# A change to a kernel

A Trainium2 kernel in Tile for eight cores. Each change is traced through the code before it is run; then its result is given, and at the end why.

## The inputs

From the reference program:

~~~python
kernel_name = 'mk_sandwich_d1_jaxref_r8_fd0450'
~~~

The reference program's inputs, by name, type and shape, before any split over the cores:

~~~text
L0_attn_hidden_states: bfloat16 [2, 512, 512]
L0_attn_in_proj_w: bfloat16 [18560, 512]
L0_attn_conv_w: bfloat16 [10240, 1, 4]
L0_attn_conv_b: bfloat16 [10240]
L0_attn_dt_bias: bfloat16 [128]
L0_attn_D: bfloat16 [128]
L0_attn_norm_w: bfloat16 [8192]
L0_attn_out_proj_w: bfloat16 [512, 8192]
L0_ffn_w1: bfloat16 [1376, 512]
L0_ffn_w3: bfloat16 [1376, 512]
L0_ffn_w2: bfloat16 [512, 1376]
L0_ffn_lora_A1: bfloat16 [16, 512]
L0_ffn_lora_B1: bfloat16 [1376, 16]
L0_ffn_lora_A3: bfloat16 [16, 512]
L0_ffn_lora_B3: bfloat16 [1376, 16]
L0_ffn_lora_A2: bfloat16 [16, 1376]
L0_ffn_lora_B2: bfloat16 [512, 16]
~~~

## The kernel

This version passes the check below.

~~~python
import concourse.bass as bass
from concourse import mybir
from concourse.kernels.custom_comms.mesh import tile_mesh_allgather_device, tile_mesh_alltoall_device
BF = mybir.dt.bfloat16
F32 = mybir.dt.float32
I32 = mybir.dt.int32
ALU = mybir.AluOpType
ACT = mybir.ActivationFunctionType
ALL8 = ("core_a", "core_b", "hbm")
GROUPS = [list(range(8))]
EPS = 1e-5
def input_shard_spec():
    return {
        "L0_attn_dt_bias": (ALL8,),
        "L0_attn_D": (ALL8,),
        "L0_attn_norm_w": (ALL8,),
        "L0_attn_out_proj_w": (None, ALL8),
    }
def kernel(tc, ins, outs):
    body(tc, ins, outs)
def body(tc, ins, outs):
    nc = tc.nc
    V, S, G, PE, SP = nc.vector, nc.scalar, nc.gpsimd, nc.tensor, nc.sync
    hs = ins["L0_attn_hidden_states"].rearrange("b s d -> (b s) d")
    win = ins["L0_attn_in_proj_w"]
    convw = ins["L0_attn_conv_w"].rearrange("c o k -> c (o k)")
    convb = ins["L0_attn_conv_b"]
    wo = ins["L0_attn_out_proj_w"]
    w1, w3, w2 = ins["L0_ffn_w1"], ins["L0_ffn_w3"], ins["L0_ffn_w2"]
    out = outs[0].rearrange("b s d -> (b s) d")
    with tc.sbuf_pool(name="con", bufs=1) as con, tc.sbuf_pool(name="wk", bufs=2) as wk, \
            tc.psum_pool(name="ps", bufs=1) as ps:
        phases = [[], [], [], []]
        def order(i, es):
            for e in es:
                tc.add_manual_dep(i.ins, e.ins.name, mybir.DependencyInfo(mybir.DependencyClass.NoSync, mybir.DependencyReason.DATA), reason="table order")
        def act_pre():
            i = S.preload_act_table_set("natural_log_exp_and_others")
            order(i, phases[1])
            return i
        def act(ph, *a, **k):
            i = S.activation(*a, **k)
            if ph == 2 and not phases[2]:
                phases[2].append(None)
                phases[2][0] = act_pre()
            if ph > 0:
                pass
            order(i, phases[ph - 1] if ph > 0 else [])
            if ph == 2:
                order(i, phases[2][:1])
            phases[ph].append(i)
            return i
        def bank(shape, dt=F32):
            return ps.tile(shape, dt, name="bk", tag="bk", bufs=8)
        def h2k(shape, dt=BF, name="h2"):
            return wk.tile(shape, dt, name=name, tag="h2", bufs=8)
        tc_region = tc.manual_schedule()
        tc_region.__enter__()
        xr = con.tile([128, 8, 512], BF, name="xr", tag="xr")
        hs_t = hs.rearrange("(t p) d -> p t d", p=128)
        for i in range(4):
            (SP if i % 2 == 0 else S).dma_start(out=xr[:, i, :], in_=hs_t[:, i, :])
        pid_sp = SP.partition_id()
        S.preload_act_table_set("natural_log_exp_and_others")
        dd = con.tile([128, 16], BF, name="dd")
        nw = con.tile([128, 8], BF, name="nw")
        with nc.allow_non_contiguous_dma(reason="small params"):
            S.dma_start(out=dd[:], in_=ins["L0_attn_D"][:].unsqueeze(0).to_broadcast([128, 16]))
            S.dma_start(out=nw[:], in_=ins["L0_attn_norm_w"].rearrange("(k p) -> p k", p=128))
        ident = con.tile([128, 128], BF, name="ident")
        tri = con.tile([128, 128], BF, name="tri")
        tri32 = con.tile([128, 128], F32, name="tri32")
        trigt = con.tile([128, 128], BF, name="trigt")
        ones32 = con.tile([128, 128], F32, name="ones32")
        iot = con.tile([128, 128], I32, name="iot")
        V.memset(ident[:], 1.0)
        V.memset(tri[:], 1.0)
        V.memset(trigt[:], 1.0)
        V.memset(ones32[:], 1.0)
        eps_t = con.tile([128, 1], F32, name="eps_t")
        V.memset(eps_t[:], EPS)
        nh = con.tile([128, 1], F32, name="nh")
        V.memset(nh[:], -0.5)
        G.affine_select(out=ident[:], in_=ident[:], pattern=[[-1, 128]], compare_op=ALU.is_equal, fill=0.0, base=0, channel_multiplier=1)
        G.affine_select(out=tri[:], in_=tri[:], pattern=[[1, 128]], compare_op=ALU.is_ge, fill=0.0, base=0, channel_multiplier=-1)
        G.affine_select(out=trigt[:], in_=trigt[:], pattern=[[-1, 128]], compare_op=ALU.is_ge, fill=0.0, base=-1, channel_multiplier=1)
        G.iota(iot[:], pattern=[[1, 128]], base=1, channel_multiplier=0)
        V.tensor_copy(tri32[:], tri[:])
        pid_g = G.partition_id()
        pid_v = V.partition_id()
        aneg = con.tile([128, 16], F32, name="aneg")
        V.tensor_scalar(aneg[:], iot[:, bass.ds(pid_v * 16, 16)], -1.0, None, op0=ALU.mult)
        wdt = con.tile([128, 4, 16], BF, name="wdt")
        wbc = con.tile([128, 2, 4, 128], BF, name="wbc")
        wx = con.tile([128, 2, 4, 512], BF, name="wx", tag="wx")
        wg = con.tile([128, 2, 4, 512], BF, name="wg", tag="wg")
        woT = con.tile([128, 8, 512], BF, name="woT")
        w1T = con.tile([128, 4, 1376], BF, name="w1T")
        w3T = con.tile([128, 4, 1376], BF, name="w3T")
        w2T = con.tile([128, 11, 512], BF, name="w2T")
        a1s = con.tile([128, 4, 16], BF, name="a1s")
        a3s = con.tile([128, 4, 16], BF, name="a3s")
        a2s = con.tile([128, 11, 16], BF, name="a2s")
        cw = con.tile([128, 10, 4], BF, name="cw")
        cb = con.tile([128, 10], BF, name="cb")
        dtb = con.tile([128, 16], BF, name="dtb")
        bcat = con.tile([128, 11, 32], BF, name="bcat")
        b2s = con.tile([128, 4, 16], BF, name="b2s")
        x_own = [con.tile([64, 512], BF, name="x_own%d" % b) for b in range(2)]
        TR = SP.dma_start_transpose
        with nc.allow_non_contiguous_dma(reason="small params"):
            G.dma_start(out=cw[:, 0:8, :], in_=convw[bass.ds(pid_g * 1024, 1024), :].rearrange("(c p) k -> p c k", p=128))
            G.dma_start(out=cw[:, 8, :], in_=convw[bass.ds(pid_g * 128 + 8192, 128), :])
            G.dma_start(out=cw[:, 9, :], in_=convw[bass.ds(pid_g * 128 + 9216, 128), :])
            G.dma_start(out=cb[:, 0:8], in_=convb[bass.ds(pid_g * 1024, 1024)].rearrange("(c p) -> p c", p=128))
            G.dma_start(out=cb[:, 8:9], in_=convb[bass.ds(pid_g * 128 + 8192, 128)].unsqueeze(1))
            G.dma_start(out=cb[:, 9:10], in_=convb[bass.ds(pid_g * 128 + 9216, 128)].unsqueeze(1))
            TR(out=wdt[:], in_=win[bass.ds(pid_sp * 16 + 18432, 16), :])
            SP.dma_start(out=dtb[:], in_=ins["L0_attn_dt_bias"][:].unsqueeze(0).to_broadcast([128, 16]))
            TR(out=wbc[:, 0], in_=win[bass.ds(pid_sp * 128 + 16384, 128), :])
            TR(out=wbc[:, 1], in_=win[bass.ds(pid_sp * 128 + 17408, 128), :])
            for i in range(2):
                TR(out=wx[:, i], in_=win[bass.ds(pid_sp * 1024 + 8192 + 512 * i, 512), :])
            SP.dma_start(out=xr[:, 4:8, :], in_=hs_t[:, 4:8, :])
            for i in range(2):
                TR(out=wg[:, i], in_=win[bass.ds(pid_sp * 1024 + 512 * i, 512), :])
            TR(out=woT[:], in_=wo[:])
            TR(out=w1T[:], in_=w1[:])
            TR(out=w3T[:], in_=w3[:])
            TR(out=w2T[:, 0:10, :], in_=w2[:, 0:1280])
            TR(out=w2T[:, 10:11, :], in_=w2[:, 1248:1376])
            TR(out=a1s[:], in_=ins["L0_ffn_lora_A1"][:])
            TR(out=a3s[:], in_=ins["L0_ffn_lora_A3"][:])
            TR(out=a2s[:, 0:10, :], in_=ins["L0_ffn_lora_A2"][:, 0:1280])
            TR(out=a2s[:, 10:11, :], in_=ins["L0_ffn_lora_A2"][:, 1248:1376])
            for o, nm in ((0, "L0_ffn_lora_B1"), (16, "L0_ffn_lora_B3")):
                SP.dma_start(out=bcat[:, 0:10, o:o + 16], in_=ins[nm][0:1280, :].rearrange("(j p) r -> p j r", p=128))
                SP.dma_start(out=bcat[:, 10, o:o + 16], in_=ins[nm][1248:1376, :])
            SP.dma_start(out=b2s[:], in_=ins["L0_ffn_lora_B2"].rearrange("(j p) r -> p j r", p=128))
            for b in range(2):
                for c in range(4):
                    SP.dma_start(out=x_own[b][16 * c:16 * c + 16, :], in_=hs[bass.ds(pid_sp * 16 + (b * 512 + c * 128), 16), :])
        hT = con.tile([128, 4, 1024], BF, name="hT")
        def ln_apply(t, m, r):
            xn = h2k([128, 512], name="xn")
            V.tensor_scalar(xn[:], xr[:, t, :], m, r, op0=ALU.subtract, op1=ALU.mult)
            pt = bank([128, 4, 128], BF)
            for k in range(4):
                PE.transpose(pt[:, k, :], xn[:, k * 128:(k + 1) * 128], ident[:])
            S.copy(hT[:, :, t * 128:(t + 1) * 128], pt[:])
        def ln_pair(i):
            mv = wk.tile([128, 2, 2], F32, name="mvp")
            for j in range(2):
                st = wk.tile([128, 6], F32, name="st")
                V.bn_stats(st[:], xr[:, 2 * i + j, :])
                V.bn_aggr(mv[:, j, :], st[:])
            rs = wk.tile([128, 2], F32, name="rsp")
            if i < 2:
                act(0, rs[:], mv[:, :, 1], ACT.Ln, bias=eps_t[:])
                act(0, rs[:], rs[:], ACT.Exp, scale=-0.5)
            else:
                V.tensor_scalar(rs[:], mv[:, :, 1], EPS, None, op0=ALU.add)
                G.tensor_tensor(rs[:], rs[:], nh[:].to_broadcast([128, 2]), op=ALU.pow)
            for j in range(2):
                ln_apply(2 * i + j, mv[:, j, 0:1], rs[:, j:j + 1])
        def ln_pair_act(i):
            mv = wk.tile([128, 2, 2], F32, name="mva", bufs=1)
            nm = wk.tile([128, 2], F32, name="nma", bufs=1)
            for j in range(2):
                jk = h2k([128, 512], name="jk")
                S.activation(jk[:], xr[:, 2 * i + j, :], ACT.Identity, accum_out=mv[:, 0, j:j + 1])
            V.tensor_scalar(nm[:], mv[:, 0, :], 1.0 / 512.0, None, op0=ALU.mult)
            V.tensor_scalar(mv[:, 0, :], nm[:], -1.0, None, op0=ALU.mult)
            for j in range(2):
                jk = h2k([128, 512], name="jk")
                S.activation(jk[:], xr[:, 2 * i + j, :], ACT.Square, bias=mv[:, 0, j:j + 1], accum_out=mv[:, 1, j:j + 1])
            rs = wk.tile([128, 2], F32, name="rsp")
            act(0, rs[:], mv[:, 1, :], ACT.Ln, bias=eps_t[:], scale=1.0 / 512.0)
            act(0, rs[:], rs[:], ACT.Exp, scale=-0.5)
            for j in range(2):
                ln_apply(2 * i + j, nm[:, j:j + 1], rs[:, j:j + 1])
        dt = con.tile([128, 8, 16], F32, name="dt")
        dA = con.tile([128, 8, 16], F32, name="dA")
        ee = con.tile([128, 3, 8, 16], F32, name="ee")
        def dt_a(b):
            bs = slice(b * 4, b * 4 + 4)
            pdt = bank([128, 4, 16])
            for t in range(4):
                for k in range(4):
                    PE.matmul(pdt[:, t, :], lhsT=hT[:, k, (b * 4 + t) * 128:(b * 4 + t + 1) * 128], rhs=wdt[:, k, :], start=(k == 0), stop=(k == 3))
            z = wk.tile([128, 4, 16], F32, name="z")
            V.tensor_tensor(z[:], pdt[:], dtb[:].unsqueeze(1).to_broadcast([128, 4, 16]), op=ALU.add)
            az = wk.tile([128, 4, 16], F32, name="az")
            V.scalar_tensor_tensor(az[:], z[:], -1.0, z[:], op0=ALU.mult, op1=ALU.max)
            act(2 * b, az[:], az[:], ACT.Exp, scale=-1.0)
            act(2 * b, az[:], az[:], ACT.Ln, bias=1.0)
            V.scalar_tensor_tensor(dt[:, bs], z[:], 0.0, az[:], op0=ALU.max, op1=ALU.add)
            V.tensor_scalar(dt[:, bs], dt[:, bs], 0.001, 100.0, op0=ALU.max, op1=ALU.min)
            V.tensor_tensor(dA[:, bs], dt[:, bs], aneg[:].unsqueeze(1).to_broadcast([128, 4, 16]), op=ALU.mult)
        def dt_b(b):
            bs = slice(b * 4, b * 4 + 4)
            pcs = bank([128, 2, 64])
            dAf = dA[:, bs].rearrange("p t h -> p (t h)")
            PE.matmul(pcs[:, 0, :], lhsT=tri32[:], rhs=dAf, start=True, stop=True)
            PE.matmul(pcs[:, 1, :], lhsT=ones32[:], rhs=dAf, start=True, stop=True)
            cs = wk.tile([128, 2, 64], F32, name="cs")
            V.tensor_copy(cs[:], pcs[:])
            act(2 * b, ee[:, 0:2, bs], cs[:].rearrange("p a (t h) -> p a t h", h=16), ACT.Exp)
            dif = wk.tile([128, 4, 16], F32, name="dif")
            V.tensor_tensor(dif[:].rearrange("p t h -> p (t h)"), cs[:, 1, :], cs[:, 0, :], op=ALU.subtract)
            act(2 * b, ee[:, 2, bs], dif[:], ACT.Exp)
            V.tensor_tensor(ee[:, 2, bs], ee[:, 2, bs], dt[:, bs], op=ALU.mult)
        Rt, Lt = {}, {}
        def rmat(t, eng):
            for q in range(2):
                R = wk.tile([128, 8, 128], BF, name="R", bufs=3)
                Rt[t, q] = R
                if eng is V:
                    for h in range(8):
                        V.tensor_scalar(R[:, h, :], tri[:], dA[:, t, q * 8 + h:q * 8 + h + 1], None, op0=ALU.mult)
                else:
                    G.tensor_tensor(R[:], tri[:].unsqueeze(1).to_broadcast([128, 8, 128]),
                                    dA[:, t, q * 8:q * 8 + 8].unsqueeze(2).to_broadcast([128, 8, 128]), op=ALU.mult)
        def seg(t, q):
            if q == 0:
                Lt[t] = wk.tile([128, 16, 128], BF, name="L", bufs=7)
            pg = bank([128, 4, 128])
            PE.matmul(pg[:].rearrange("p h l -> p (h l)"), lhsT=trigt[:], rhs=Rt[t, q // 2][:, (q % 2) * 4:(q % 2) * 4 + 4, :], start=True, stop=True)
            act(2 * (t // 4), Lt[t][:, q * 4:q * 4 + 4, :], pg[:], ACT.Exp)
        NP = 8
        Pb = [con.tile([128, 516], BF, name="P%d" % i) for i in range(NP)]
        pctr = [0]
        Pof, accbc, axs = {}, {}, {}
        dg = con.tile([128, 8, 3, 128], BF, name="dg")
        def make_dg():
            for ct in range(8):
                G.tensor_tensor(dg[:, ct], ident[:].unsqueeze(1).to_broadcast([128, 3, 128]),
                                cw[:, ct, 0:3].unsqueeze(2).to_broadcast([128, 3, 128]), op=ALU.mult)
        def proj(b, ct):
            pp = bank([128, 512])
            for k in range(4):
                w = wbc[:, ct - 8, k, :] if ct >= 8 else wx[:, ct // 4, k, (ct % 4) * 128:(ct % 4 + 1) * 128]
                PE.matmul(pp[:], lhsT=w, rhs=hT[:, k, b * 512:(b + 1) * 512], start=(k == 0), stop=(k == 3))
            P = Pb[pctr[0] % NP]
            pctr[0] += 1
            S.copy(P[:, 4:516], pp[:])
            Pof[b, ct] = P
            if ct < 8:
                a = wk.tile([128, 512], BF, name="ax", bufs=6)
                V.tensor_scalar(a[:], P[:, 4:516], cwf[:, ct, 3:4], cbf[:, ct:ct + 1], op0=ALU.mult, op1=ALU.add)
                axs[b, ct] = a
        def convbc(b, ct):
            P = Pof[b, ct]
            if ct == 8:
                accbc[b] = wk.tile([128, 2, 512], BF, name="accbc", bufs=1)
            a = accbc[b][:, ct - 8, :]
            V.tensor_scalar(a, P[:, 4:516], cwf[:, ct, 3:4], cbf[:, ct:ct + 1], op0=ALU.mult, op1=ALU.add)
            for k in range(3):
                tm = wk.tile([128, 512], BF, name="tm", bufs=1)
                V.tensor_scalar(tm[:], P[:, 1 + k:513 + k], cwf[:, ct, k:k + 1], None, op0=ALU.mult)
                V.tensor_tensor(a, a, tm[:], op=ALU.add)
        bcT, btok, xtok, sg = {}, {}, {}, {}
        def bc_silu(b):
            bcT[b] = wk.tile([128, 2, 512], BF, name="bcT")
            btok[b] = wk.tile([128, 4, 128], BF, name="btok")
            act(2 * b + 1, bcT[b][:], accbc[b][:], ACT.Silu)
            pt = bank([128, 4, 128], BF)
            for t in range(4):
                PE.transpose(pt[:, t, :], bcT[b][:, 0, t * 128:(t + 1) * 128], ident[:])
            V.tensor_copy(btok[b][:], pt[:])
        def xT(b, ct):
            if ct == 0:
                xtok[b] = con.tile([128, 4, 1024], BF, name="xtok%d" % b, tag=("xtok", "wx")[b])
            pt = bank([128, 4, 128])
            P = Pof[b, ct]
            for t in range(4):
                for k in range(3):
                    PE.matmul(pt[:, t, :], lhsT=P[:, 1 + k + t * 128:129 + k + t * 128], rhs=dg[:, ct, k, :], start=(k == 0), stop=False)
                PE.matmul(pt[:, t, :], lhsT=axs[b, ct][:, t * 128:(t + 1) * 128], rhs=ident[:], start=False, stop=True)
            act(2 * b + 1, xtok[b][:, :, ct * 128:(ct + 1) * 128], pt[:], ACT.Silu)
        def gate(t, j):
            if j == 0:
                sg[t] = wk.tile([128, 1024], BF, name="sg", bufs=4)
            pp = bank([128, 512])
            for k in range(4):
                PE.matmul(pp[:], lhsT=hT[:, k, t * 128:(t + 1) * 128], rhs=wg[:, j, k, :], start=(k == 0), stop=(k == 3))
            act(2 * (t // 4) + 1, sg[t][:, j * 512:(j + 1) * 512], pp[:], ACT.Silu)
        DI = con.tile([128, 16, 128], BF, name="DI")
        def make_di():
            G.tensor_tensor(DI[:], ident[:].unsqueeze(1).to_broadcast([128, 16, 128]),
                            dd[:].unsqueeze(2).to_broadcast([128, 16, 128]), op=ALU.mult)
        xd, xw, tm2, prev, ygs, ygTs, sss = {}, {}, {}, {}, {}, {}, {}
        def s1(b, c):
            t = b * 4 + c
            tk = slice(c * 128, (c + 1) * 128)
            pcb = bank([128, 128])
            PE.matmul(pcb[:], lhsT=bcT[b][:, 0, tk], rhs=bcT[b][:, 1, tk], start=True, stop=True)
            cbm = wk.tile([128, 128], BF, name="cbm")
            V.tensor_tensor(cbm[:], pcb[:], tri[:], op=ALU.mult)
            V.tensor_tensor(Lt[t][:], Lt[t][:], cbm[:].unsqueeze(1).to_broadcast([128, 16, 128]), op=ALU.mult)
            xt = xtok[b][:, c, :].rearrange("p (h d) -> p h d", d=64)
            if c < 3:
                xw[t] = h2k([128, 16, 64], name="xw")
                G.tensor_tensor(xw[t][:], xt, ee[:, 2, t, :].unsqueeze(2).to_broadcast([128, 16, 64]), op=ALU.mult)
            xd[t] = h2k([128, 16, 64], name="xd")
            G.tensor_tensor(xd[t][:], xt, dt[:, t, :].unsqueeze(2).to_broadcast([128, 16, 64]), op=ALU.mult)
        def stt(b, c):
            t = b * 4 + c
            np_ = wk.tile([128, 1024], BF, name="prev", bufs=3)
            if c > 0:
                tm2 = h2k([128, 16, 64], name="tm2")
                G.tensor_tensor(tm2[:], prev[t - 1][:].rearrange("p (h d) -> p h d", d=64),
                                ee[:, 1, t, :].unsqueeze(2).to_broadcast([128, 16, 64]), op=ALU.mult)
                tm2f = tm2[:].rearrange("p h d -> p (h d)")
            xwf = xw[t][:].rearrange("p h d -> p (h d)")
            for j in range(2):
                sl = slice(j * 512, (j + 1) * 512)
                pst = bank([128, 512])
                PE.matmul(pst[:], lhsT=btok[b][:, c, :], rhs=xwf[:, sl], start=True, stop=True)
                if c == 0:
                    S.copy(np_[:, sl], pst[:])
                else:
                    V.tensor_tensor(np_[:, sl], pst[:], tm2f[:, sl], op=ALU.add)
            prev[t] = np_
        pys, pos = {}, {}
        def s2(b, c):
            t = b * 4 + c
            tk = slice(c * 128, (c + 1) * 128)
            for j in range(2):
                if c > 0:
                    po = bank([128, 512])
                    PE.matmul(po[:], lhsT=bcT[b][:, 1, tk], rhs=prev[t - 1][:, j * 512:(j + 1) * 512], start=True, stop=True)
                    pos[t, j] = po
            for j in range(2):
                py = bank([128, 512])
                for i in range(8):
                    h = j * 8 + i
                    o = py[:, i * 64:(i + 1) * 64]
                    PE.matmul(o, lhsT=DI[:, h, :], rhs=xtok[b][:, c, h * 64:(h + 1) * 64], start=True, stop=False)
                    PE.matmul(o, lhsT=Lt[t][:, h, :], rhs=xd[t][:, h, :], start=False, stop=True)
                pys[t, j] = py
        def s3(b, c):
            t = b * 4 + c
            yg = h2k([128, 1024], name="yg")
            ygs[t] = yg
            t1 = h2k([128, 16, 64], name="t1") if c > 0 else None
            for j in range(2):
                if c > 0:
                    V.tensor_tensor(t1[:, j * 8:j * 8 + 8, :], pos[t, j][:].rearrange("p (h d) -> p h d", d=64),
                                    ee[:, 0, t, j * 8:j * 8 + 8].unsqueeze(2).to_broadcast([128, 8, 64]), op=ALU.mult)
            for j in range(2):
                sl = slice(j * 512, (j + 1) * 512)
                if c > 0:
                    V.tensor_tensor(yg[:, sl], pys[t, j][:], t1[:, j * 8:j * 8 + 8, :].rearrange("p h d -> p (h d)"), op=ALU.add)
                else:
                    V.tensor_tensor(yg[:, sl], pys[t, j][:], sg[t][:, sl], op=ALU.mult)
            if c > 0:
                V.tensor_tensor(yg[:], yg[:], sg[t][:], op=ALU.mult)
        def s4(b, c):
            t = b * 4 + c
            yg = ygs[t]
            pt = bank([128, 8, 128], BF)
            for k in range(8):
                PE.transpose(pt[:, k, :], yg[:, k * 128:(k + 1) * 128], ident[:])
            ygT = h2k([128, 8, 128], name="ygT")
            ygTs[t] = ygT
            S.copy(ygT[:], pt[:])
            sq = h2k([128, 1024], name="sq")
            ss = wk.tile([128, 1], F32, name="ss")
            S.activation(sq[:], yg[:], ACT.Square, accum_out=ss[:])
            r1 = wk.tile([128, 1], F32, name="r1", bufs=3)
            sss[t] = r1
            V.tensor_scalar(r1[:], ss[:], 1.0 / 1024.0, EPS, op0=ALU.mult, op1=ALU.add)
            G.tensor_tensor(r1[:], r1[:], nh[:], op=ALU.pow)
        def s5(b, c):
            t = b * 4 + c
            pout = bank([128, 512])
            for k in range(8):
                PE.matmul(pout[:], lhsT=ygTs[t][:, k, :], rhs=woT[:, k, :], start=(k == 0), stop=(k == 7))
            part = wk.tile([128, 512], BF, name="part", bufs=2)
            S.activation(part[:], pout[:], ACT.Copy, scale=sss[t][:, 0:1])
            cc.remote_dma_broadcast_einops(recv[:, t, :], part[:], remote_sem=cc.sems[2 * b + c // 3], rearrange="R (S p) f -> S (R p) f")
        selw = con.tile([128, 112], BF, name="selw")
        V.memset(selw[:], 0.0)
        aT = con.tile([128, 2, 4, 128], BF, name="aT")
        vvs = [con.tile([128, 64], BF, name="vv%d" % b) for b in range(2)]
        bT = con.tile([128, 1408], BF, name="bT")
        b2T = con.tile([128, 512], BF, name="b2T")
        def prep0():
            G.memset(aT[:], 0.0)
            for v_ in vvs:
                G.memset(v_[:], 0.0)
            G.memset(bT[:], 0.0)
            G.memset(b2T[:], 0.0)
        def prep1():
            for k in range(8):
                V.tensor_scalar(woT[:, k, :], woT[:, k, :], nwf[:, k:k + 1], None, op0=ALU.mult)
        def prep2():
            V.tensor_copy(aT[:, 0, :, 0:16], a1s[:])
            V.tensor_copy(aT[:, 1, :, 16:32], a3s[:])
            for j0 in range(0, 11, 6):
                n = min(6, 11 - j0)
                pt = bank([32, 6, 128], BF)
                for j in range(n):
                    PE.transpose(pt[:, j, :], bcat[:, j0 + j, :], ident[:])
                V.tensor_scalar(bT[0:32, j0 * 128:(j0 + n) * 128], pt[:, 0:n, :].rearrange("p j c -> p (j c)"), 2.0, None, op0=ALU.mult)
            pt = bank([16, 4, 128], BF)
            for j in range(4):
                PE.transpose(pt[:, j, :], b2s[:, j, :], ident[:])
            V.tensor_scalar(b2T[0:16, :], pt[:].rearrange("p j c -> p (j c)"), 2.0, None, op0=ALU.mult)
        F = {}
        def rstd_small(src):
            st = wk.tile([64, 6], F32, name="st6")
            V.bn_stats(st[:], src)
            mv = wk.tile([64, 2], F32, name="mv6")
            V.bn_aggr(mv[:], st[:])
            rs = wk.tile([64, 1], F32, name="rs6")
            V.tensor_scalar(rs[:], mv[:, 1:2], EPS, None, op0=ALU.add)
            G.tensor_tensor(rs[:], rs[:], nh[0:64], op=ALU.pow)
            return mv, rs
        def f0(b):
            po = bank([64, 512])
            cc.wait_inc(cc.sems[2 * b], 48, acquire=[recv[:, 4 * b:4 * b + 3, :]])
            for c in range(4):
                if c == 3:
                    cc.wait_inc(cc.sems[2 * b + 1], 16, acquire=[recv[:, 4 * b + 3, :]])
                PE.matmul(po[:], lhsT=selw[:, 48 - 16 * c:112 - 16 * c], rhs=recv[:, 4 * b + c, :], start=(c == 0), stop=(c == 3))
            mv, rs = rstd_small(po[:])
            mr = wk.tile([64, 1], F32, name="mr")
            V.tensor_scalar(mr[:], mv[:, 0:1], rs[:, 0:1], None, op0=ALU.mult)
            xs = wk.tile([64, 512], F32, name="x1")
            V.scalar_tensor_tensor(xs[:], po[:], rs[:, 0:1], x_own[b][:], op0=ALU.mult, op1=ALU.add)
            mv, rs = rstd_small(xs[:])
            hn = h2k([64, 512], name="hn")
            V.tensor_scalar(hn[:], xs[:], mv[:, 0:1], rs[:, 0:1], op0=ALU.subtract, op1=ALU.mult)
            F[b, 'x1'], F[b, 'hn'], F[b, 'mr'] = xs, hn, mr
        def f1(b):
            pt = bank([128, 4, 64], BF)
            for k in range(4):
                PE.transpose(pt[:, k, :], F[b, 'hn'][:, k * 128:(k + 1) * 128], ident[0:64, 0:64])
            h2T = wk.tile([128, 4, 64], BF, name="h2T")
            V.tensor_copy(h2T[:], pt[:])
            V.tensor_scalar(F[b, 'x1'][:], F[b, 'x1'][:], F[b, 'mr'][:, 0:1], None, op0=ALU.subtract)
            pu = bank([128, 2, 64])
            for m in range(2):
                for k in range(4):
                    PE.matmul(pu[:, m, :], lhsT=aT[:, m, k, :], rhs=h2T[:, k, :], start=(k == 0), stop=(k == 3))
            u = wk.tile([128, 2, 64], BF, name="u")
            V.tensor_copy(u[:], pu[:])
            F[b, 'h2T'], F[b, 'u'] = h2T, u
        def f2(b, i):
            j0 = i * 4
            n = min(4, 11 - j0)
            h2T, u = F[b, 'h2T'], F[b, 'u']
            if i == 0:
                F[b, 'g'] = h2k([128, 11, 64], name="g")
            g = F[b, 'g']
            pf = bank([128, 2, 4, 64])
            for m, wT in ((0, w1T), (1, w3T)):
                for j in range(j0, j0 + n):
                    c0 = min(j * 128, 1248)
                    o = pf[:, m, j - j0, :]
                    for k in range(4):
                        PE.matmul(o, lhsT=wT[:, k, c0:c0 + 128], rhs=h2T[:, k, :], start=(m == 0 and j == j0 and k == 0), stop=False)
                for j in range(j0, j0 + n):
                    PE.matmul(pf[:, m, j - j0, :], lhsT=bT[:, j * 128:(j + 1) * 128], rhs=u[:, m, :], start=False, stop=(m == 1 and j == j0 + n - 1))
            sl = wk.tile([128, 4, 64], BF, name="sl")
            act(3, sl[:, 0:n, :], pf[:, 0, 0:n, :], ACT.Silu)
            V.tensor_tensor(g[:, j0:j0 + n, :], pf[:, 1, 0:n, :], sl[:, 0:n, :], op=ALU.mult)
            if i == 2:
                V.memset(g[0:32, 10, :], 0.0)
        def f3(b):
            g = F[b, 'g']
            pf2 = bank([64, 512])
            for j in range(8):
                PE.matmul(pf2[:], lhsT=g[:, j, :], rhs=w2T[:, j, :], start=(j == 0), stop=False)
            pv = bank([16, 64])
            for j in range(11):
                PE.matmul(pv[:], lhsT=a2s[:, j, :], rhs=g[:, j, :], start=(j == 0), stop=(j == 10))
            vv = vvs[b]
            V.tensor_copy(vv[0:16, :], pv[:])
            for j in range(8, 11):
                PE.matmul(pf2[:], lhsT=g[:, j, :], rhs=w2T[:, j, :], start=False, stop=False)
            PE.matmul(pf2[:], lhsT=vv[:], rhs=b2T[:], start=False, stop=True)
            F[b, 'pf2'] = pf2
        def f4(b):
            pf2 = F[b, 'pf2']
            mv, rs = rstd_small(pf2[:])
            ln2 = h2k([64, 512], F32, name="ln2")
            V.tensor_scalar(ln2[:], pf2[:], mv[:, 0:1], rs[:, 0:1], op0=ALU.subtract, op1=ALU.mult)
            fin = h2k([64, 512], name="fin")
            V.tensor_tensor(fin[:], ln2[:], F[b, 'x1'][:], op=ALU.add)
            cc.remote_dma_broadcast_einops(every[b * 512:(b + 1) * 512, :].rearrange("(c r p) f -> c r p f", c=4, r=8), fin[:],
                                           remote_sem=cc.sems[4 + b], repeat="R (c p) f -> S c R p f", sizes={"c": 4, "p": 16})
        def f5(b):
            cc.wait_inc(cc.sems[4 + b], 16, acquire=[every[b * 512:(b + 1) * 512, :]])
            SP.dma_start(out=out[b * 512:(b + 1) * 512, :], in_=every[b * 512:(b + 1) * 512, :])
        cwf = con.tile([128, 10, 4], F32, name="cwf")
        cbf = con.tile([128, 10], F32, name="cbf")
        nwf = con.tile([128, 8], F32, name="nwf")
        for p_ in Pb:
            V.memset(p_[:, 0:4], 0.0)
        warm = h2k([128, 512], name="warm")
        G.memset(warm[:], 0.0)
        wps = bank([128, 512])
        for i in range(10):
            PE.matmul(wps[:], lhsT=warm[:, 0:128], rhs=warm[:], start=(i == 0), stop=(i == 9))
        ln_pair(0)
        ln_pair(1)
        V.tensor_copy(cwf[:], cw[:])
        V.tensor_copy(cbf[:], cb[:])
        dt_a(0)
        make_dg()
        proj(0, 8)
        proj(0, 9)
        rmat(0, V)
        proj(0, 0)
        seg(0, 0)
        seg(0, 1)
        proj(0, 1)
        rmat(1, G)
        seg(0, 2)
        seg(0, 3)
        convbc(0, 8)
        proj(0, 2)
        convbc(0, 9)
        dt_b(0)
        for q in range(4):
            seg(1, q)
        proj(0, 3)
        rmat(2, V)
        rmat(3, G)
        proj(0, 4)
        for q in range(4):
            seg(2, q)
        proj(0, 5)
        for q in range(4):
            seg(3, q)
        proj(0, 6)
        proj(0, 7)
        tc_region.__exit__(None, None, None)
        tc_region = tc.manual_schedule(engines={mybir.EngineType.SP})
        tc_region.__enter__()
        V.tensor_reduce(selw[:, 48:64], ident[:].rearrange("p (r j) -> p j r", r=8), op=ALU.max, axis=mybir.AxisListType.X)
        bc_silu(0)
        xT(0, 0)
        xT(0, 1)
        xT(0, 2)
        make_di()
        xT(0, 3)
        ln_pair(2)
        xT(0, 4)
        xT(0, 5)
        ln_pair(3)
        xT(0, 6)
        xT(0, 7)
        prep0()
        gate(0, 0)
        gate(0, 1)
        gate(1, 0)
        gate(1, 1)
        recv = con.tile([128, 8, 512], BF, name="recv", tag="xr")
        every = nc.dram_tensor("every", [1024, 512], BF)
        with tc.collective(replica_groups=GROUPS, shared_outs=[recv[:], every[:]], sems=6) as cc:
            V.tensor_copy(nwf[:], nw[:])
            def A1(i):
                todo = [lambda: (gate(2, 0), gate(2, 1)), lambda: (gate(3, 0), gate(3, 1)), lambda: (dt_a(1), proj(1, 8)), lambda: (rmat(4, G), dt_b(1)),
                        lambda: (convbc(1, 8), proj(1, 9)), lambda: (convbc(1, 9), [seg(4, q) for q in range(4)]),
                        lambda: (rmat(5, G), proj(1, 0)), lambda: (proj(1, 1),), lambda: [seg(5, q) for q in range(4)],
                        lambda: (proj(1, 2), rmat(6, G)), lambda: proj(1, 3), lambda: proj(1, 4),
                        lambda: ([seg(6, q) for q in range(4)], rmat(7, G)), lambda: proj(1, 5), lambda: [seg(7, q) for q in range(4)],
                        lambda: (bc_silu(1), proj(1, 6)), lambda: (proj(1, 7), xT(1, 0)),
                        lambda: (xT(1, 1), xT(1, 2)), lambda: (xT(1, 3), xT(1, 4), xT(1, 5)), lambda: (xT(1, 6), xT(1, 7)),
                        lambda: (gate(4, 0), gate(4, 1)), lambda: (gate(5, 0), gate(5, 1)), lambda: gate(6, 0), ]
                if i < len(todo):
                    todo[i]()
            def B(b):
                yield s1(b, 0)
                yield s1(b, 1)
                yield stt(b, 0)
                yield s2(b, 0)
                yield s3(b, 0)
                yield s1(b, 2)
                yield stt(b, 1)
                yield s2(b, 1)
                yield s4(b, 0)
                yield s3(b, 1)
                yield s5(b, 0)
                yield s1(b, 3)
                yield stt(b, 2)
                yield s2(b, 2)
                yield s4(b, 1)
                yield s3(b, 2)
                yield s5(b, 1)
                yield s2(b, 3)
                yield s4(b, 2)
                yield s3(b, 3)
                yield s5(b, 2)
                yield s4(b, 3)
                yield s5(b, 3)
            for i, _ in enumerate(B(0)):
                A1(i)
                if i == 7:
                    prep1()
                if i == 12:
                    prep2()
            for i, _ in enumerate(B(1)):
                if i < 3:
                    gate((6, 7, 7)[i], (1, 0, 1)[i])
                if i == 14:
                    f0(0)
                if i == 20:
                    f1(0)
            for i in range(3):
                f2(0, i)
            f3(0)
            f4(0)
            f0(1)
            f1(1)
            for i in range(3):
                f2(1, i)
            f3(1)
            f5(0)
            f4(1)
            f5(1)
        tc_region.__exit__(None, None, None)
~~~

## The check

Each version is built for the chip and then run in the instruction-level simulator with its race detector on. The run must end, and the outputs must be finite and agree with the reference within bounds. A version can fail by a data race, a semaphore race, a deadlock, NaN or inf, wrong values, a read of memory that it has not written, or a refusal by the build. The simulator fills memory that was never written with NaN and refuses most reads of bytes that still belong to an earlier tile. Tile gives a tile its slot at its first write; tiles of one tag take their slots in the order in which the code first writes them, while other ready work may be reordered; a deadlock over slots is found when the kernel is built.

## Change 1, to the kernel above

~~~diff
--- before.py
+++ after.py
@@ -66,7 +66,6 @@
         nw = con.tile([128, 8], BF, name="nw")
         with nc.allow_non_contiguous_dma(reason="small params"):
             S.dma_start(out=dd[:], in_=ins["L0_attn_D"][:].unsqueeze(0).to_broadcast([128, 16]))
-            S.dma_start(out=nw[:], in_=ins["L0_attn_norm_w"].rearrange("(k p) -> p k", p=128))
         ident = con.tile([128, 128], BF, name="ident")
         tri = con.tile([128, 128], BF, name="tri")
         tri32 = con.tile([128, 128], F32, name="tri32")
@@ -124,6 +123,7 @@
             SP.dma_start(out=xr[:, 4:8, :], in_=hs_t[:, 4:8, :])
             for i in range(2):
                 TR(out=wg[:, i], in_=win[bass.ds(pid_sp * 1024 + 512 * i, 512), :])
+            SP.dma_start(out=nw[:], in_=ins["L0_attn_norm_w"].rearrange("(k p) -> p k", p=128))
             TR(out=woT[:], in_=wo[:])
             TR(out=w1T[:], in_=w1[:])
             TR(out=w3T[:], in_=w3[:])
@@ -536,15 +536,16 @@
         proj(0, 5)
         for q in range(4):
             seg(3, q)
-        proj(0, 6)
-        proj(0, 7)
         tc_region.__exit__(None, None, None)
+        tc.no_sync_barrier()
         tc_region = tc.manual_schedule(engines={mybir.EngineType.SP})
         tc_region.__enter__()
         V.tensor_reduce(selw[:, 48:64], ident[:].rearrange("p (r j) -> p j r", r=8), op=ALU.max, axis=mybir.AxisListType.X)
         bc_silu(0)
         xT(0, 0)
+        proj(0, 6)
         xT(0, 1)
+        proj(0, 7)
         xT(0, 2)
         make_di()
         xT(0, 3)
~~~

### Trace

1. The diff by hunk.
 - Hunk 1 removes the ScalarE-queue DMA into `nw` ([128, 8] bf16, pool `con`, own tag).
 - Hunk 2 issues the same DMA from `SP`, after the two `wg` transposes and before `woT`.
 - Hunk 3 takes `proj(0, 6)` and `proj(0, 7)` out of the first manual region, adds `tc.no_sync_barrier()` between the regions, and calls them after `xT(0, 0)` and `xT(0, 1)`. Touched: tags `bk` (8 slots), `ax` (6), buffers `Pb[0]` and `Pb[1]`.

2. The `nw` DMA. Does it still have permission for 2-byte runs? It sits inside the second `with nc.allow_non_contiguous_dma(reason="small params")`, which encloses all the `TR` lines. The shard holds 8192/8 = 1024 values, so "(k p) -> p k" with p=128 gives [128, 8], equal to the tile. With 128 partitions it spreads over 16 engines, about 64 descriptors each, far below 65,535.

3. Is an ordinary DMA between crossbar transposes a hazard? The Trainium skill on DMA says transposes from different streams must be serialised, while a transpose beside ordinary DMAs needs nothing. All transposes here are still on `SP`, so there is one stream.

4. Who reads `nw`? Only `V.tensor_copy(nwf[:], nw[:])` inside the collective, much later in the code; `prep1` then reads `nwf`. The write still precedes that read, and Tile places the wait on a tracked tile. `nw` shares no slot.

5. Slots of `P`. `pctr` gives (0,8)→0, (0,9)→1, (0,0)→2, (0,1)→3, through (0,5)→7; then (0,6)→8%8=0 and (0,7)→1. The earlier readers of `Pb[0]` and `Pb[1]` are `convbc(0, 8)` and `convbc(0, 9)`, both still ahead in the first region. The move leaves the sequence of `proj` calls unchanged, so (1,8) still lands on `Pb[2]`, last read by `xT(0, 0)`, and (1,7) on (18+1)%8... recount in the next step.

6. Correction of that count: b=1 runs 8, 9, 0, ..., 7 with counters 10 to 19, so (1,7) has 19%8 = 3, first used by (0,1) and then by (1,9). `convbc(1, 9)` comes at entry 5 of `todo`, before `proj(1, 7)` at entry 16. No reader is overtaken.

7. Slots of `ax`. Before the barrier (0,0) to (0,5) fill all 6. Tile (0,6) needs the slot of (0,0), whose last reader is the matmul in `xT(0, 0)`. Could the barrier cut that reader off from its writer? Both are now after it, with `xT(0, 0)` before `proj(0, 6)`. Likewise (0,7) takes the slot of (0,1) after `xT(0, 1)`. Had the two calls stayed ahead of the barrier, they would have waited for a later reader; the move removes exactly that.

8. Does any other tag ahead of the barrier need a release that falls behind it?
 - `R`, 3 slots: eight tiles, all read by `seg(0..3, q)` before the barrier.
 - `L`, 7 slots: four tiles.
 - `h2`, 8 slots: `warm` and four `xn`, each consumed there.
 - `accbc`, 1 slot: one tile, read by `bc_silu(0)` after; the next is for b=1.
 - `tm`, 1 slot: six uses, each read by the next add.
 - `bk`: each bank is evacuated in its own function; `wps` has no reader.
 Nothing waits across.

9. Reads after the move. `xT(0, 6)` reads `Pof[0, 6]`, `axs[0, 6]` and `dg[:, 6]`; the dictionary entries are set by `proj(0, 6)`, called earlier, and `dg` comes from `make_dg()` in the first region. Columns 0:4 of every `P` come from the memset. `wx[:, 1, k, 256:512]` is loaded on `SP`. `xtok[1]` takes the `wx` slot only at `xT(1, 0)`, after `proj(1, 7)`.

10. Table order. `bc_silu(0)` is phase 1 and orders its Silu after all of `phases[0]`, whose members so far lie before the barrier. The moved `S.copy` calls are not in any phase. No backward edge crosses.

11. Banks between `xT(0, 0)` and `proj(0, 6)`: first writes go in code order and every bank gets its evacuation by `act` or `S.copy` without needing a later bank. No cycle forms.

12. `tc.no_sync_barrier()` itself: its definition is not printed, and the Trainium skill does not say. It removes no semaphore wait from any printed line; read as a scheduling boundary, steps 7, 8 and 10 satisfy it.

13. Weighing. The riskiest access is the write of `axs[0, 6]` into the slot of `axs[0, 0]`; `xT(0, 0)` standing before `proj(0, 6)` on the same side of the barrier closes it. A pass is forecast, with the remaining doubt on the barrier's own handling.

Verdict before the run: it passes the check (chance of passing: 84 in 100).

### Result

The version passed the check.

## Why change 1 passed

A near version deadlocked:

~~~text
concourse.bass_interp.DeadlockException: Deadlock detected!
Tile ax_523 (needed by I-524, InstTensorScalarPtr from kernel.py::250) is waiting for a slot of tag 'ax' (without tag= or offset=, a tile's tag is its name) of pool 'wk' (bufs=6); all of that tag's slots are held by ax_366, ax_381, ax_410, ax_451, ax_481, ax_502.
If the tiles on a line above must be live at the same time, raise bufs= for their tag or give some of them another tag.
Core 0, ins I-532, InstTensorScalarPtr from kernel.py::250 deadlocked waiting for instruction I-524, InstTensorScalarPtr from kernel.py::250 to start in instruction I-532
[cut]
~~~

From that version to this one:

~~~diff
--- before.py
+++ after.py
@@ -537,6 +537,4 @@
         for q in range(4):
             seg(3, q)
-        proj(0, 6)
-        proj(0, 7)
         tc_region.__exit__(None, None, None)
         tc.no_sync_barrier()
@@ -546,5 +544,7 @@
         bc_silu(0)
         xT(0, 0)
+        proj(0, 6)
         xT(0, 1)
+        proj(0, 7)
         xT(0, 2)
         make_di()
~~~

The risk was tag `ax`: `a = wk.tile([128, 512], BF, name="ax", bufs=6)`. The code itself gives the count. `proj(0, 0)` to `proj(0, 5)` fill all six slots before `tc.no_sync_barrier()`, and the only readers of each tile are the four matmuls of `xT(0, ct)` with `rhs=ident[:]`, one for each `t`, and that function is called after it. A seventh tile therefore needs a release from beyond the barrier.

This version calls `proj(0, 6)` after `xT(0, 0)` and `proj(0, 7)` after `xT(0, 1)`. Each new `ax` tile then finds the slot of (0, 0) or (0, 1) already given a reader on its own side of the barrier.

The near version left both calls ahead of the barrier. Its message says `ax_523` "is waiting for a slot of tag 'ax'", with all six held by `ax_366` to `ax_502`. Likely I-524 is the `tensor_scalar` of `proj(0, 6)` and I-532 that of `proj(0, 7)`; the message does not name the calls.

The starting kernel also made eight such tiles before any `xT`, but with no barrier between: likely the matmuls in `xT` could run on TensorE while VectorE waited. That later work cannot pass `tc.no_sync_barrier()` is inferred from the deadlock; its definition is not printed. The build found the cycle, so the near version gives no program.

The trace in hindsight. The forecast was right. Step 7 decided it: six `ax` slots filled before the barrier, and `xT(0, 0)` and `xT(0, 1)` on the same side as the two moved calls. Its counterfactual, "they would have waited for a later reader", is what the near run shows.

The recounts hold: `Pb` counter 19 gives slot 3, eight `R` tiles, six uses of `tm`, `proj(1, 7)` at entry 16.

Step 12 rested on an assumed meaning of `tc.no_sync_barrier()`, whose definition is not printed; the near deadlock supports reading it as a boundary for slot releases. The pass settles that doubt for the build and the simulator; no chip run is shown.

To carry over. When a change puts `tc.no_sync_barrier()` between a tag's writers and its readers, count the tiles of that tag first written ahead of it whose readers come behind it: more of them than `bufs` deadlocked here, and moving the surplus writers behind the first readers cured it.
